# A change to a kernel

A Trainium2 kernel in raw Bass. Each change is traced through the code before it is run; then its result is given, and at the end why.

## The inputs

From the reference program:

~~~python
kernel_name = 'mk_macaron_d2_jaxref_r8_c2bab6'
~~~

The reference program's inputs, by name, type and shape:

~~~text
L0_attn_x: float32 [4, 1024, 128]
L0_attn_qkv_w: float32 [384, 128]
L0_attn_qkv_b: float32 [384]
L0_attn_proj_w: float32 [128, 128]
L0_attn_proj_b: float32 [128]
L0_ffn_W_r: float32 [128, 128]
L0_ffn_W_k: float32 [128, 128]
L0_ffn_W_v: float32 [128, 128]
L0_ffn_mu_r: float32 [128]
L0_ffn_mu_k: float32 [128]
L1_attn_Wq: float32 [128, 128]
L1_attn_bq: float32 [128]
L1_attn_Wk: float32 [128, 128]
L1_attn_bk: float32 [128]
L1_attn_Wv: float32 [128, 128]
L1_attn_bv: float32 [128]
L1_attn_Wo: float32 [128, 128]
L1_attn_bo: float32 [128]
L1_ffn_norm_scale: float32 [128]
L1_ffn_w_router: float32 [8, 128]
L1_ffn_w_up: float32 [8, 512, 128]
L1_ffn_w_down: float32 [8, 128, 256]
~~~

## The kernel

This version passes the check below. Parts that the changes do not touch are left out, as marked.

~~~python
from contextlib import ExitStack
from itertools import chain
import numpy as np
import concourse.bass as bass
from concourse import mybir
F32 = mybir.dt.float32
BF16 = mybir.dt.bfloat16
I32 = mybir.dt.int32
U32 = mybir.dt.uint32
ALU = mybir.AluOpType
ACT_FN = mybir.ActivationFunctionType
AX_X = mybir.AxisListType.X
P = 128
BATCH, SEQ, DIM = 4, 1024, 128
TOKENS = BATCH * SEQ
TILES = TOKENS // P
TPB = SEQ // P
BANK = 512
TPG = BANK // P
GROUPS = TILES // TPG
HEADS, HD = 16, 8
EXPERTS, TOPK, HIDDEN = 8, 2, 256
LN_EPS, RMS_EPS = 1e-5, 1e-6
SLOT_TILES = TOKENS * TOPK // P + EXPERTS - 1
SLOTS = SLOT_TILES * P
EXPERT_COLS = 2 * HIDDEN + HIDDEN // P * DIM
Q_PARTS = (0, 0, 1, 1, 0, 2)
K_PARTS = (0, 1, 0, 1, 2, 0)
QK_ROWS = len(Q_PARTS) * HD
MAX_ROWS = 2
MAX_SCORE = 60.0
STACK = 64
PAIRS = HEADS // 2
HEADS_PER_GROUP = 4
class Step:
    def __init__(self, issue):
        self.issue, self.raises = issue, []
    def then_inc(self, sem, by):
        self.raises.append((sem, by))
class Queue:
    def __init__(self):
        self.steps, self.registers = [], {}
    def put(self, issue):
        self.steps.append(Step(issue))
        return self.steps[-1]
    def issue_all(self, engine):
        for step in self.steps:
            instruction = step.issue(engine)
            for sem, by in step.raises:
                instruction.then_inc(sem, by)
    def only_if(self, flag, body):
        def issue(engine):
            with engine.If(engine.value_load(flag, min_val=0, max_val=1) != 0):
                body.issue_all(engine)
        self.put(issue)
    def wait_ge(self, *a):
        return self.put(lambda e: e.wait_ge(*a))
    def dma_start(self, *a, **k):
        return self.put(lambda e: e.dma_start(*a, **k))
    def indirect_dma_start(self, *a, **k):
        return self.put(lambda e: e.indirect_dma_start(*a, **k))
    def matmul(self, *a, **k):
        return self.put(lambda e: e.matmul(*a, **k))
    def load_offset(self, key, offset):
        def issue(e):
            self.registers[key] = e.value_load(offset, min_val=0, max_val=(EXPERTS - 1) * EXPERT_COLS)
        self.put(issue)
    def matmul_by_expert(self, out, stationary, moving, width, key, start=True, stop=True):
        return self.put(lambda e: e.matmul(out, stationary, moving[:, bass.ds(self.registers[key], width)],
                                           start=start, stop=stop))
    def transpose(self, *a, **k):
        return self.put(lambda e: e.transpose(*a, **k))
    def activation(self, *a, **k):
        return self.put(lambda e: e.activation(*a, **k))
    def memset(self, *a, **k):
        return self.put(lambda e: e.memset(*a, **k))
    def tensor_copy(self, *a, **k):
        return self.put(lambda e: e.tensor_copy(*a, **k))
    def tensor_scalar(self, *a, **k):
        return self.put(lambda e: e.tensor_scalar(*a, **k))
    def tensor_tensor(self, *a, **k):
        return self.put(lambda e: e.tensor_tensor(*a, **k))
    def scalar_tensor_tensor(self, *a, **k):
        return self.put(lambda e: e.scalar_tensor_tensor(*a, **k))
    def tensor_tensor_scan(self, *a, **k):
        return self.put(lambda e: e.tensor_tensor_scan(*a, **k))
    def tensor_reduce(self, *a, **k):
        return self.put(lambda e: e.tensor_reduce(*a, **k))
    def reciprocal(self, *a, **k):
        return self.put(lambda e: e.reciprocal(*a, **k))
    def bn_stats(self, *a, **k):
        return self.put(lambda e: e.bn_stats(*a, **k))
    def bn_aggr(self, *a, **k):
        return self.put(lambda e: e.bn_aggr(*a, **k))
class Program:
    def __init__(self, nc):
        self.sbuf_tensor, self.psum_tensor = nc.sbuf_tensor, nc.psum_tensor
        self.semaphore, self.dram_tensor = nc.semaphore, nc.dram_tensor
        self.tensor, self.vector, self.scalar, self.gpsimd, self.sync = (Queue() for _ in range(5))
    def build(self, nc):
        with nc.Block() as block:
            block.tensor(self.tensor.issue_all)
            block.vector(self.vector.issue_all)
            block.scalar(self.scalar.issue_all)
            block.gpsimd(self.gpsimd.issue_all)
            block.sync(self.sync.issue_all)
class Signal:
    def __init__(self, nc, ctx, name):
        self.sem, self.count, self.name = ctx.enter_context(nc.semaphore(name)), 0, name
    def after(self, instruction, by=1):
        instruction.then_inc(self.sem, by)
        self.count += by
        return (self, self.count)
def wait(engine, *marks):
    for mark in marks:
        if mark is not None:
            engine.wait_ge(mark[0].sem, mark[1])
class Ring:
    def __init__(self, banks):
        self.banks, self.free, self.n = list(banks), [None] * len(banks), -1
    def take(self):
        self.n = (self.n + 1) % len(self.banks)
        return self.n, self.banks[self.n], self.free[self.n]
    def narrow(self, engine, other, banks):
        wait(engine, *self.free)
        wait(other, *self.free)
        self.banks, self.free, self.n = list(banks), [None] * len(banks), -1
class Stage:
    def __init__(self, core, name):
        self.core, self.nc, self.name, self.ctx = core, core.nc, name, ExitStack()
        ctx = core.ctx
        self.pe = Signal(self.nc, ctx, f"{name}_pe")
        self.dve = Signal(self.nc, ctx, f"{name}_dve")
        self.act = Signal(self.nc, ctx, f"{name}_act")
        self.pool = Signal(self.nc, ctx, f"{name}_pool")
        self.dmas = []
    def sbuf(self, name, shape, dtype=F32):
        return self.ctx.enter_context(self.nc.sbuf_tensor(f"{self.name}_{name}", shape, dtype))
    def dma_signal(self, name):
        s = Signal(self.nc, self.core.ctx, f"{self.name}_{name}")
        self.dmas.append(s)
        return s
    def close(self):
        for engine in self.core.engines:
            for s in (self.pe, self.dve, self.act, self.pool, *self.dmas):
                if s.count:
                    wait(engine, (s, s.count))
        self.ctx.close()
PRODUCT, LONG_PRODUCT, OTHER = "uses the tensor engine", "fills the time of two such pieces", "uses others only"
class Side:
    def __init__(self):
        self.work = []
        self.rest = 0
    def add(self, work, first=False):
        one = [work, next(work)]
        self.work.insert(0 if first else len(self.work), one)
        return one
    def piece(self, one):
        try:
            one[1] = next(one[0])
        except StopIteration:
            self.work.remove(one)
    def run(self):
        products = 0
        for one in self.work[:2]:
            kind = one[1]
            if kind != OTHER:
                products += 1
                if self.rest or products > 1:
                    continue
            self.piece(one)
            if kind == LONG_PRODUCT:
                self.rest = 2
        self.rest = max(0, self.rest - 1)
    def finish(self, one):
        while one in self.work:
            self.piece(one)
    def finish_all(self):
        while self.work:
            self.finish(self.work[0])
class Core:
    def __init__(self, nc, ctx):
        self.nc, self.ctx = nc, ctx
        self.engines = (nc.tensor, nc.vector, nc.scalar, nc.gpsimd, nc.sync)
    def sbuf(self, name, shape, dtype=F32):
        return self.ctx.enter_context(self.nc.sbuf_tensor(name, shape, dtype))
def take_statistics(core, st, group, ready):
    wait(core.nc.vector, ready)
    for t in range(group * TPG, (group + 1) * TPG):
        m = st.dve.after(core.nc.vector.bn_stats(out=core.stats[:, t, :], in_=core.x[:, t, :]))
    wait(core.nc.vector, m)
    for t in range(group * TPG, (group + 1) * TPG):
        st.dve.after(core.nc.vector.bn_aggr(out=core.moments[:, t, :], in_=core.stats[:, t, :]))
def norm_factors(core, st, with_rms=False):
    nc = core.nc
    V = nc.vector
    var, std, fix = (st.sbuf(f"ln_{k}", [P, TILES]) for k in ("var", "std", "fix"))
    st.rstd = st.sbuf("rstd", [P, TILES])
    def chained(instruction):
        m = st.dve.after(instruction)
        wait(V, m)
        return m
    def inverse_root(m, out):
        wait(nc.scalar, m)
        m = st.act.after(nc.scalar.activation(std[:, :], var[:, :], ACT_FN.Sqrt))
        wait(V, m)
        chained(V.reciprocal(out, std[:, :]))
        chained(V.tensor_tensor(fix[:, :], var[:, :], out, ALU.mult))
        chained(V.tensor_tensor(fix[:, :], fix[:, :], out, ALU.mult))
        chained(V.tensor_scalar(fix[:, :], fix[:, :], -0.5, 1.5, ALU.mult, ALU.add))
        return chained(V.tensor_tensor(out, out, fix[:, :], ALU.mult))
# ... lines 212 to 214 left out
        st.scale_rms = st.sbuf("rms_scale", [P, TILES])
# ... lines 216 to 220 left out
def normalised(core, st, group, out, factors_ready, free=None):
    V = core.nc.vector
    wait(V, factors_ready, free)
    for i in range(TPG):
        t = group * TPG + i
        m = st.dve.after(V.tensor_scalar(out[:, i, :], core.x[:, t, :], core.moments[:, t, 0:1], st.rstd[:, t:t + 1],
                                         ALU.subtract, ALU.mult))
    return m
def to_channels(core, st, ring, source, ready, out, engine):
    nc = core.nc
    slot, bank, free = ring.take()
    wait(nc.tensor, free, ready)
    for i in range(TPG):
        m = nc.tensor.transpose(core.ps[:, bank, i * P:(i + 1) * P], source[:, i, :], core.ident[:, :])
# ... lines 235 to 242 left out
def channel_mix(core, name, w, mu_r, mu_k):
    nc = core.nc
    T, V, A, G = nc.tensor, nc.vector, nc.scalar, nc.gpsimd
    st = Stage(core, name)
    ring = Ring(range(8))
    m_factors = norm_factors(core, st)
    xt = st.sbuf("xt", [P, BATCH, 1 + SEQ])
    m_zero = st.pool.after(G.memset(xt[:, :, 0:1], 0.0))
    rest = st.sbuf("rest", [P, 2])
# ... lines 252 to 259 left out
    NB = 2
# ... lines 261 to 265 left out
        slot, bank, free = ring.take()
# ... lines 267 to 279 left out
    def normalise(g):
        if g < GROUPS:
            m_xn[g] = normalised(core, st, g, xn[:, g % NB, :, :], m_factors, m_xn_read.get(g - NB))
    def turn(g):
        if g < GROUPS:
            b, at = g // 2, (g % 2) * BANK
            m_xn_read[g], m_xt[g] = to_channels(core, st, ring, xn[:, g % NB, :, :], m_xn[g],
                                                xt[:, b, 1 + at:1 + at + BANK], "act")
# ... lines 288 to 290 left out
    for g in range(GROUPS):
        b, at = g // 2, (g % 2) * BANK
        turn(g + 1)
        slot, bank, free = ring.take()
# ... lines 295 to 301 left out
        slot, bank, free = ring.take()
        wait(T, free)
        for i in range(TPG):
            o = core.ps[:, bank, i * P:(i + 1) * P]
            T.matmul(o, xt[:, b, 1 + at + i * P:1 + at + (i + 1) * P], mixed[:, 0, :], start=True, stop=False)
            m = T.matmul(o, xt[:, b, at + i * P:at + (i + 1) * P], mixed[:, 1, :], start=False, stop=True)
        m = st.pe.after(m)
        wait(A, m, m_value_free.get(g - NB))
# ... lines 310 to 319 left out
def project_group(core, st, ring, heads_out, ready, group, weights, bias_rows, scratch, scratch_free):
    nc = core.nc
    T, V = nc.tensor, nc.vector
    slot, bank, free = ring.take()
# ... lines 324 to 328 left out
    m = ring.free[slot] = st.dve.after(V.tensor_copy(scratch, core.ps[:, bank, :]))
    yield PRODUCT
    slot, bank, free = ring.take()
    wait(T, free, m)
    for i in range(TPG):
        m = T.matmul(core.ps[:, bank, i * P:(i + 1) * P], scratch[:, i * P:(i + 1) * P], weights, start=True, stop=True)
    m_scratch = m = st.pe.after(m)
    xg = core.x[:, group * TPG:(group + 1) * TPG, :]
# ... lines 337 to 340 left out
    m_added = st.pool.after(nc.gpsimd.tensor_tensor(xg, xg, bias_rows[:, None, :].broadcast_to([P, TPG, DIM]), ALU.add))
    return m_read, m_scratch, m_added
def load_stacks(core, signal, parts, qk, stack):
    for s in range(2):
        for row, part in enumerate(K_PARTS if qk else Q_PARTS):
            src = parts[qk, part].rearrange("(r s d) t -> s d r t", s=2, d=HD)[s]
            rows = slice(s * STACK + row * HD, s * STACK + (row + 1) * HD)
            m = signal.after(core.nc.sync.dma_start(stack[rows, s, :, :] if qk else stack[rows, :, :], src), 16)
    return m
def softmax_attention(core, w, dram):
    nc = core.nc
    T, V, A, G, S = nc.tensor, nc.vector, nc.scalar, nc.gpsimd, nc.sync
    st = Stage(core, "attn")
    VW = HD + 1
    HALVES = SEQ // BANK
    LAG, NP = 2, 3
    HEAD_GROUPS = HEADS // HEADS_PER_GROUP
    SCORE_BANKS, PV_BANK, AUX_BANKS = ((0, 1), (2, 3), (4, 5)), 6, (7,)
    qs = st.sbuf("q_stack", [P, 2, PAIRS, SEQ], BF16)
    ks = st.sbuf("k_stack", [P, 2, 2, PAIRS, SEQ], BF16)
    v = st.sbuf("v", [P, 2, TPB, HEADS, VW])
    probs = st.sbuf("probs", [P, NP, HEADS_PER_GROUP * BANK])
    xn = st.sbuf("xn", [P, TPG, DIM])
    xt = st.sbuf("xt", [P, SEQ])
    t_cos, t_sin = (st.sbuf(k, [P, BANK]) for k in ("t_cos", "t_sin"))
    roped, square = (st.sbuf(k, [P, 2, BANK]) for k in ("roped", "square"))
    parts = st.sbuf("parts", [P, 2, 3, BANK], BF16)
    k_norms = st.sbuf("k_norms", [P, HALVES])
    k_top, k_of = st.sbuf("k_top", [P, 1]), st.sbuf("k_of", [P, HEADS])
    q_norm = st.sbuf("q_norm", [P, TPB, HEADS])
    upper, lower, width, neg_max = (st.sbuf(k, [P, HEADS, TPB]) for k in ("upper", "lower", "width", "neg_max"))
    lowest = st.sbuf("lowest", [P, 1])
    wide = st.sbuf("wide", [P, BATCH], I32)
    half_max = st.sbuf("half_max", [P, HEADS, TPB, HALVES])
    max_parts = st.sbuf("max_parts", [P, 2, P], BF16)
# ... lines 376 to 383 left out
    m_factors = norm_factors(core, st)
    wait(V, core.m_rope)
    def blank_stacks(buffer):
        ones = float(np.frombuffer(np.array([0x3F80, 0x3F80], np.uint16).tobytes(), np.float32)[0])
        def fill(rows, stacks, value):
            m = st.pool.after(G.memset(stacks[rows].rearrange("p r t -> p (r t)").bitcast(F32), value))
            wait(G, m)
            return m
        fill(slice(0, P), qs[:, buffer, :, :], 0.0)
        for s in range(2):
            fill(slice((1 - s) * STACK, (2 - s) * STACK), ks[:, buffer, s, :, :], 0.0)
            m = fill(slice(s * STACK + 32, (s + 1) * STACK), ks[:, buffer, s, :, :], ones)
        return m
    m_blank = {0: blank_stacks(0)}
    ring = Ring(range(8))
    own_head = core.own_block[:, :].rearrange("p (h c) -> p h c", c=HD + 1)[:, :, 0]
    m_stack_free, m_v_free = [None, None], [None, None]
    m_stack, m_v, m_max, m_xt = {}, {}, {}, {}
    m_xn_read, m_xt_read, m_squared, m_parts_stored = {}, None, [None, None], [None, None]
    m_norms = None
    def rows_in(b):
        for half in range(HALVES):
            g = HALVES * b + half
            m = normalised(core, st, g, xn[:, :, :], m_factors, m_xn_read.get(g - 1))
            yield PRODUCT
            wait(V, m_xt_read)
            m_xn_read[g], m_xt[b, half] = to_channels(core, st, ring, xn[:, :, :], m,
                                                      xt[:, half * BANK:(half + 1) * BANK], "dve")
    def project(b):
        turns = [(qk, half) for qk in range(2) for half in range(HALVES)]
        m_rotated, m_square = {}, {}
        def rotate(i):
            nonlocal m_xt_read
            qk, half = turns[i]
            cols = slice(half * BANK, (half + 1) * BANK)
            for which in range(2):
                yield LONG_PRODUCT
                slot, bank, free = ring.take()
                wait(T, free, m_xt[b, half])
                m = m_xt_read = st.pe.after(T.matmul(core.ps[:, bank, :], w["qk"][:, 2 * qk + which, :], xt[:, cols],
                                                     start=True, stop=True))
                wait(V, m, m_rotated.get(i - 1))
                table, dst = ((core.cos, t_cos), (core.sin, t_sin))[which]
                m = ring.free[slot] = st.dve.after(V.scalar_tensor_tensor(
                    dst[:, :], core.ps[:, bank, :], w["qk_bias"][:, 2 * qk + which:2 * qk + which + 1],
                    table[:, cols], ALU.add, ALU.mult))
            wait(G, m)
            m_rotated[i] = st.pool.after(G.tensor_tensor(roped[:, i % 2, :], t_cos[:, :], t_sin[:, :], ALU.add))
        def split(i):
            qk, half = turns[i]
            cols = slice(half * BANK, (half + 1) * BANK)
            k = i % 2
            wait(V, m_rotated[i], m_squared[k])
            m = m_square[i] = st.dve.after(V.tensor_tensor(square[:, k, :], roped[:, k, :], roped[:, k, :], ALU.mult))
            wait(V, m, m_parts_stored[k])
            for part in range(3):
                m = st.dve.after(V.tensor_copy(parts[:, k, part, :], roped[:, k, :]))
                wait(V, m)
                if part < 2:
                    m = st.dve.after(V.tensor_tensor(roped[:, k, :], roped[:, k, :], parts[:, k, part, :], ALU.subtract))
                    wait(V, m)
            wait(S, m, m_stack.get(b - 2))
            m_parts_stored[k] = parts_dma[k].after(
                S.dma_start(dram["parts"][b % 2, qk, :, :, cols].rearrange("k p t -> p k t"), parts[:, k, :, :]), 16)
        def norms(i):
            nonlocal m_norms
            qk, half = turns[i]
            k = i % 2
            slot, bank, free = ring.take()
            wait(T, free, m_square[i])
            if qk:
                m = m_squared[k] = st.pe.after(T.matmul(core.ps[:, bank, :], core.same_head[:, :], square[:, k, :],
                                                        start=True, stop=True))
                wait(V, m, m_norms)
                m_norms = ring.free[slot] = st.dve.after(V.tensor_reduce(k_norms[:, half:half + 1],
                                                                        core.ps[:, bank, :], AX_X, ALU.max))
                return
            for j in range(TPG):
                m = T.matmul(core.ps[:, bank, j * HEADS:(j + 1) * HEADS], square[:, k, j * P:(j + 1) * P], own_head,
                             start=True, stop=True)
            m = m_squared[k] = st.pe.after(m)
            wait(V, m)
            m_norms = ring.free[slot] = st.dve.after(V.tensor_copy(
                q_norm[:, half * TPG:(half + 1) * TPG, :].rearrange("p t h -> p (t h)"),
                core.ps[:, bank, 0:TPG * HEADS]))
        yield from rotate(0)
        for i in range(len(turns)):
            if i + 1 < len(turns):
                yield from rotate(i + 1)
            yield OTHER
            split(i)
            yield LONG_PRODUCT if turns[i][0] else PRODUCT
            norms(i)
            if i % HALVES == HALVES - 1:
                fill_stacks(b, turns[i][0])
    def values(b):
        nonlocal m_xt_read
        wait(V, m_v_one)
        for half in range(HALVES):
            yield LONG_PRODUCT
            slot, bank, free = ring.take()
            wait(T, free, m_xt[b, half])
            for i in range(TPG):
                at = half * BANK + i * P
                m = T.matmul(core.ps[:, bank, i * P:(i + 1) * P], xt[:, at:at + P], w["v"], start=True, stop=True)
            m_xt_read = m = st.pe.after(m)
            wait(V, m, m_v_free[b % 2])
            m_v[b] = ring.free[slot] = st.dve.after(V.tensor_tensor(
                v[:, b % 2, half * TPG:(half + 1) * TPG, :, 0:HD],
                core.ps[:, bank, :].rearrange("p (t h d) -> p t h d", t=TPG, h=HEADS),
                w["v_bias"].rearrange("p (h d) -> p h d", h=HEADS)[:, None, :, :].broadcast_to([P, TPG, HEADS, HD]),
                ALU.add))
    def fill_stacks(b, qk):
        wait(S, *m_parts_stored, m_stack_free[b % 2], m_blank[b % 2])
        m_stack[b] = load_stacks(core, stack_dma[b % 2], dram["parts"][b % 2], qk,
                                 (ks[:, b % 2, :, :, :] if qk else qs[:, b % 2, :, :]))
    def true_maxima(b):
        pe, dve = Signal(nc, core.ctx, f"max_pe{b}"), Signal(nc, core.ctx, f"max_dve{b}")
        products, reductions = Queue(), Queue()
        turns = [(pair, qt, s, half) for pair in range(PAIRS) for qt in range(TPB) for s in range(2)
                 for half in range(HALVES)]
        m_reduced = {}
        for i, (pair, qt, s, half) in enumerate(turns):
            rows = slice(s * STACK, s * STACK + QK_ROWS)
            bank = AUX_BANKS[i % len(AUX_BANKS)]
            wait(products, m_reduced.get(i - len(AUX_BANKS)))
            m = pe.after(products.matmul(core.ps[:, bank, :], qs[rows, b % 2, pair, qt * P:(qt + 1) * P],
                                         ks[rows, b % 2, s, pair, half * BANK:(half + 1) * BANK], start=True, stop=True))
            wait(reductions, m)
            m_reduced[i] = dve.after(reductions.tensor_reduce(half_max[:, 2 * pair + s, qt, half:half + 1],
                                                              core.ps[:, bank, :], AX_X, ALU.max))
        wait(reductions, m_reduced[len(turns) - 1])
        m = dve.after(reductions.tensor_reduce(
            neg_max[:, :, :].rearrange("p h q -> p (h q)"), half_max[:, :, :, :].rearrange("p h q k -> p (h q) k"),
            AX_X, ALU.max, negate=True))
        wait(products, m)
        return products, reductions
    def chained(instruction):
        m = st.dve.after(instruction)
        wait(V, m)
        return m
    def shifts(b):
        SAMPLE = BANK // (HEADS_PER_GROUP * TPB)
        yield PRODUCT
        wait(V, m_norms)
        chained(V.tensor_reduce(k_top[:, :], k_norms[:, :], AX_X, ALU.max))
        m = chained(V.tensor_scalar(k_of[:, :], own_head, k_top[:, 0:1], 1.0 / HD, ALU.mult, ALU.mult))
        slot, bank, free = ring.take()
        wait(T, free, m)
        m = st.pe.after(T.matmul(core.ps[:, bank, 0:HEADS], core.ones_f[:, :], k_of[:, :], start=True, stop=True))
        wait(V, m)
        ring.free[slot] = chained(V.tensor_tensor(
# ... lines 536 to 538 left out
        for s, first in ((s, first) for s in range(2) for first in range(0, PAIRS, HEADS_PER_GROUP)):
            yield PRODUCT
            slot, bank, free = ring.take()
            wait(T, free, m_stack[b])
# ... lines 543 to 561 left out
        slot, bank, free = ring.take()
# ... lines 563 to 567 left out
        products, reductions = true_maxima(b)
# ... lines 569 to 571 left out
        slot, bank, free = ring.take()
        m = st.pe.after(T.transpose(core.ps[:, bank, 0:P], neg_max[:, :, :].rearrange("p h q -> p (h q)"),
                                    core.ident[:, :]))
        wait(V, m, (max_store, max_store.count) if max_store.count else None)
        chained(V.tensor_copy(max_parts[:, 0, :], core.ps[:, bank, 0:P]))
        m = ring.free[slot] = st.dve.after(V.tensor_tensor(max_parts[:, 1, :], core.ps[:, bank, 0:P],
# ... lines 578 to 581 left out
        for s in range(2):
            first = s * STACK + QK_ROWS
            src = dram["maxima"][b].rearrange("k (r s j) q -> s k r (j q)", s=2, j=TPB)[s]
            m_max[b] = max_load.after(S.dma_start(qs[first:first + MAX_ROWS, b % 2, :, :], src), 16)
    def prepare(b, pause):
        yield from rows_in(b)
        yield from project(b)
        yield from values(b)
        for _ in range(pause):
            yield OTHER
        yield from shifts(b)
# ... lines 593 to 596 left out
    def scores_and_exp(n, b, group, half, kt):
        if kt == group == half == 0:
            wait(T, m_max[b])
        for e in range(2):
            k = (2 * n + e) % len(SCORE_BANKS)
            pair = 2 * group + e
            wait(T, slot_free[k])
            for s in range(2):
                m = T.matmul(core.ps[:, SCORE_BANKS[k][s], :], ks[:, b % 2, s, pair, kt * P:(kt + 1) * P],
                             qs[:, b % 2, pair, half * BANK:(half + 1) * BANK], start=True, stop=True)
            m = m_stack_free[b % 2] = st.pe.after(m)
            wait(A, m, m_pv.get(n - NP) if e == 0 else None)
            slot_free[k] = st.act.after(A.activation(
                probs[:, n % NP, 2 * e * BANK:2 * (e + 1) * BANK],
                core.ps[:, SCORE_BANKS[k][0]:SCORE_BANKS[k][1] + 1, :].rearrange("p a n -> p (a n)"), ACT_FN.Exp,
                scale=HD ** -0.5))
        m_exp[n] = slot_free[k]
    def weighted_sums(n, b, group, half, kt):
        wait(T, m_exp[n], *((m_v[b], pv_free[0]) if kt == 0 else ()))
        for j in range(HEADS_PER_GROUP):
            m = T.matmul(core.ps[32 * j:32 * j + VW, PV_BANK, :], v[:, b % 2, kt, HEADS_PER_GROUP * group + j, :],
                         probs[:, n % NP, j * BANK:(j + 1) * BANK], start=kt == 0, stop=kt == TPB - 1)
        m_pv[n] = m_v_free[b % 2] = st.pe.after(m)
        if kt == TPB - 1:
            side.add(divide(m_pv[n], b, group, half), first=True)
    def divide(m, b, group, half):
        k = (HALVES * group + half) % 2
        wait(V, m, m_sums_read[k])
        m = pv_free[0] = st.dve.after(V.tensor_copy(sums[:, k, :], core.ps[:, PV_BANK, :]))
        yield PRODUCT
        slot, bank, free = ring.take()
        wait(T, m, free)
# ... lines 629 to 633 left out
        m = st.dve.after(V.reciprocal(inv[:, k, :, :], got[:, :, :, HD]))
        wait(V, m, m_heads_read[half] if group == 0 else None)
        out = heads_out[:, half, :, group * 32:(group + 1) * 32].rearrange("p t (j d) -> p t j d", d=HD)
        m = ring.free[slot] = st.dve.after(V.tensor_tensor(
            out, got[:, :, :, 0:HD], inv[:, k, :, :, None].broadcast_to([P, TPG, HEADS_PER_GROUP, HD]), ALU.mult))
        if group == HEAD_GROUPS - 1:
            yield PRODUCT
            g = HALVES * b + half
            m_heads_read[half], m_scratch[0], m = yield from project_group(
                core, st, ring, heads_out[:, half, :, :], m, g, w["proj"], w["proj_bias"], scratch[:, :], m_scratch[0])
            yield OTHER
            yield OTHER
            take_statistics(core, st, g, m)
    for _ in prepare(0, 0):
        pass
    ring.narrow(T, V, AUX_BANKS)
    m_pv_zero = st.dve.after(V.memset(core.ps[:, PV_BANK, :], 0.0))
    wait(T, m_pv_zero)
    m_blank[1] = blank_stacks(1)
    side, ahead = Side(), None
    steps = [(b, group, half, kt) for b in range(BATCH) for group in range(HEAD_GROUPS) for half in range(HALVES)
             for kt in range(TPB)]
    for n in range(len(steps) + LAG):
        if n < len(steps):
            if steps[n][1:] == (0, 0, 0):
                side.finish(ahead)
                b = steps[n][0]
                ahead = side.add(prepare(b + 1, 10)) if b + 1 < BATCH else None
            scores_and_exp(n, *steps[n])
        if n >= LAG:
            weighted_sums(n - LAG, *steps[n - LAG])
        side.run()
    side.finish_all()
    st.close()
def experts(core, name, w, dram):
    nc = core.nc
    T, V, A, G, S = nc.tensor, nc.vector, nc.scalar, nc.gpsimd, nc.sync
    st = Stage(core, name)
    SCORE = 7
    ring = Ring(range(SCORE))
    m_factors = norm_factors(core, st, with_rms=True)
    xl, xr = st.sbuf("xl", [P, TILES, DIM]), st.sbuf("xr", [P, TILES, DIM])
    token_dma = st.dma_signal("token_store")
    rows = dram["tokens"].rearrange("(t p) c -> p t c", p=P)
    NX = 3
    xrt = st.sbuf("xrt", [P, NX, BANK])
    m_xl, m_xrt, m_score = {}, {}, {}
    def router(g):
        wait(T, m_xrt[g])
        for i in range(TPG):
            at = (g * TPG + i) * EXPERTS
            m = T.matmul(core.ps[:, SCORE, at:at + EXPERTS], xrt[:, g % NX, i * P:(i + 1) * P], w["router"],
                         start=True, stop=True)
        m_score[g] = st.pe.after(m)
    def normalise(g):
        if g < GROUPS:
            m_xl[g] = normalised(core, st, g, xl[:, g * TPG:(g + 1) * TPG, :], m_factors)
    normalise(0)
    normalise(1)
    for g in range(GROUPS):
        tiles = slice(g * TPG, (g + 1) * TPG)
        normalise(g + 2)
        wait(A, m_xl[g])
# ... lines 697 to 708 left out
    def wide(k, dtype=F32):
        return st.sbuf(k, N8, dtype)
    def bc(narrow):
        return narrow[:, :, None].broadcast_to(N8)
    def v_(instruction):
        m = st.dve.after(instruction)
        wait(V, m)
        return m
    score, key, scored2 = wide("score"), wide("key"), wide("scored2")
# ... lines 718 to 736 left out
    both = wide("both", BF16)
# ... lines 738 to 796 left out
    CHUNK = 16
# ... lines 798 to 803 left out
    CR, CT = [P, CHUNK, P], [P, CHUNK, SLOT_TILES]
    for k in range(TILES * TOPK // CHUNK):
# ... lines 806 to 815 left out
        m_weight = st.pool.after(G.tensor_tensor(tile_value[:, k % 2, :, 1, :], tile_hot[:, k % 2, :, :],
                                                 weight_c[:, :, None].broadcast_to(CT), ALU.mult))
        wait(T, m_row, m_weight, free_l if k == 0 else None)
        for i in range(CHUNK):
            n = k * CHUNK + i
# ... lines 821 to 839 left out
    NG, NB = 6, 3
# ... lines 841 to 847 left out
    XT, UP, HT, DOWN = (0, 1), (2, 3), (4, 5), (6, 7)
# ... lines 849 to 852 left out
    def gather(j):
        wait(G, m_xt.get(j - NG))
        m_g[j] = gather_dma[j % NG].after(G.indirect_dma_start(
            out=gathered[:, j % NG, :], out_offset=None, in_=dram["tokens"],
            in_offset=bass.IndirectOffsetOnAxis(ap=src_i[:, j:j + 1], axis=0)), 16)
    def turn(j):
        wait(T, m_g[j], m_gt.get(j - 2))
        m_xt[j] = st.pe.after(T.transpose(core.ps[:, XT[j % 2], 0:P], gathered[:, j % NG, :], core.ident[:, :]))
        wait(V, m_xt[j], m_up.get(j - NB))
        m_gt[j] = st.dve.after(V.tensor_copy(gt[:, j % NB, :], core.ps[:, XT[j % 2], 0:P]))
    def up(j):
        wait(T, m_gt[j], m_h.get(j - 2), m_silu.get(j - 2))
        bank = UP[j % 2]
        m_up[j] = st.pe.after(T.matmul_by_expert(core.ps[:, bank, :], gt[:, j % NB, :], w["all"], 2 * HIDDEN, j))
        wait(A, m_up[j], m_h.get(j - NB))
        m_silu[j] = st.act.after(A.activation(silu[:, j % NB, :], core.ps[:, bank, HIDDEN:2 * HIDDEN], ACT_FN.Silu))
        wait(V, m_silu[j], m_htp.get(j - NB))
        m_h[j] = st.dve.after(V.tensor_tensor(h[:, j % NB, :], core.ps[:, bank, 0:HIDDEN], silu[:, j % NB, :], ALU.mult))
    def turn_hidden(j):
        wait(T, m_h[j], m_ht.get(j - 2))
        bank = HT[j % 2]
        for k in range(2):
            m = T.transpose(core.ps[:, bank, k * P:(k + 1) * P], h[:, j % NB, k * P:(k + 1) * P], core.ident[:, :])
        m_htp[j] = st.pe.after(m)
        wait(A, m_htp[j], m_down.get(j - NB))
        m_ht[j] = st.act.after(A.activation(ht[:, j % NB, :], core.ps[:, bank, 0:HIDDEN], ACT_FN.Copy))
    def down(j):
        wait(T, m_ht[j], m_y.get(j - 2))
        bank = DOWN[j % 2]
        for k in range(2):
            m = T.matmul_by_expert(core.ps[:, bank, 0:DIM], ht[:, j % NB, k * P:(k + 1) * P],
                                   w["all"][:, 2 * HIDDEN + k * DIM:], DIM, j, start=k == 0, stop=k == 1)
        m_down[j] = st.pe.after(m)
        free = (scatter_dma[j % NG], scatter_dma[j % NG].count) if j >= NG else None
        wait(A, m_down[j], free)
        m_y[j] = st.act.after(A.activation(y[:, j % NG, :], core.ps[:, bank, 0:DIM], ACT_FN.Copy,
                                           scale=listed[:, 1, j:j + 1]))
    def scatter(j):
        wait(G, m_y[j])
        scatter_dma[j % NG].after(G.indirect_dma_start(
            out=dram["routed"], out_offset=bass.IndirectOffsetOnAxis(ap=dst_i[:, j:j + 1], axis=0),
            in_=y[:, j % NG, :], in_offset=None), 16)
    AHEAD = 4
# ... lines 896 to 920 left out
    NK = 4
# ... lines 922 to 936 left out
def linear_attention(core, w, dram):
    nc = core.nc
    T, V, A, G, S = nc.tensor, nc.vector, nc.scalar, nc.gpsimd, nc.sync
    st = Stage(core, "lin")
    VW, PAD = HD + 1, P // HEADS_PER_GROUP
    HEAD_GROUPS = HEADS // HEADS_PER_GROUP
    SCORE_BANKS, OUT_BANKS, AUX_BANKS = (0, 1, 2, 3), (4, 5), (6, 7)
    NQ, NS = 3, 5
# ... lines 945 to 950 left out
    xn, xt = st.sbuf("xn", [P, 2, TPG, DIM]), st.sbuf("xt", [P, 2, BANK])
    z, e, ln, rest = (st.sbuf(n, [P, 2, BANK]) for n in ("z", "e", "ln", "rest"))
    parts = st.sbuf("parts", [P, 2, 3, BANK], BF16)
    scores = st.sbuf("scores", [P, NS, BANK])
    state, update = st.sbuf("state", [P, 2, HEADS, VW]), st.sbuf("update", [P, 2, HEADS, VW])
# ... lines 956 to 962 left out
    def blank_stacks(n):
        G.memset(ks[:, n, :, :, :].rearrange("p s r t -> p (s r t)").bitcast(F32), 0.0)
        return st.pool.after(G.memset(qs[:, n, :, :].rearrange("p r t -> p (r t)").bitcast(F32), 0.0))
    m_blank = {0: blank_stacks(0)}
    for bank in OUT_BANKS:
# ... lines 968 to 977 left out
    m_xn_read, m_xt_read, m_rest_read, m_k_read, m_parts = {}, {}, {}, {}, {}
# ... lines 979 to 981 left out
    m_group_end = {}
    def prepare(g):
        n = g % NQ
        m = normalised(core, st, g, xn[:, g % 2, :, :], m_factors, m_xn_read.get(g - 2))
        yield PRODUCT
        wait(A, m_xt_read.get(g - 2))
        m_xn_read[g], m_xt = to_channels(core, st, ring, xn[:, g % 2, :, :], m, xt[:, g % 2, :], "act")
        yield PRODUCT
# ... lines 990 to 1003 left out
        slot, bank, free = ring.take()
# ... lines 1005 to 1008 left out
        m_xt_read[g] = m = st.pe.after(m)
# ... lines 1010 to 1015 left out
        engine, done = (G, V), (st.pool, st.dve)
# ... lines 1017 to 1026 left out
        for i in (1, 0):
            wait(engine[i], *m_rest[i])
            m = done[i].after(engine[i].tensor_tensor(rest[:, i, :], ln[:, i, :], rest[:, i, :], ALU.add))
            wait(V, m, m_group_end.get(g - NQ) if i == 0 else m_k_read.get(g - 2))
            m_value[i] = m_rest_read[g, i] = st.dve.after(V.scalar_tensor_tensor(
                dst[i], z[:, i, :], 0.0, rest[:, i, :], ALU.max, ALU.add))
            yield OTHER
        m_q[g] = m_value[0]
        def rounded(i, part):
            if part == 0:
                wait(A, (parts_dma[i], parts_dma[i].count) if parts_dma[i].count else None)
            wait(A, m_value[i])
            m_part[i] = st.act.after(A.activation(parts[:, i, part, :], rest[:, i, :] if part else dst[i], ACT_FN.Copy))
        def less(i, part):
            wait(engine[i], m_part[i], m_rest_read[g, i])
            m_value[i] = done[i].after(engine[i].tensor_tensor(
                rest[:, i, :], rest[:, i, :] if part else dst[i], parts[:, i, part, :], ALU.subtract))
        def stored(i):
            m_parts_made[g, i] = m_part[i]
            wait(S, m_part[i], m_stack.get(g - NQ))
            m_parts[g, i] = parts_dma[i].after(S.dma_start(dram["lin_parts"][n, i].rearrange("k p t -> p k t"),
                                                           parts[:, i, :, :]), 16)
# ... lines 1049 to 1053 left out
        slot, bank, free = ring.take()
# ... lines 1055 to 1076 left out
    def fill_stacks(g):
        wait(S, m_parts[g, 0], m_parts[g, 1], m_group_scored.get(g - NQ), m_blank[g % NQ])
        n = g % NQ
        for qk, stack in ((0, qs[:, n, :, :]), (1, ks[:, n, :, :, :])):
            m_stack[g] = load_stacks(core, stack_dma[n], dram["lin_parts"][n], qk, stack)
    m_masked, m_av, m_inter, m_state = {}, {}, {}, {}
    score_free, out_free = [None] * len(SCORE_BANKS), [None] * 2
    def own_scores(n, g, c, gr):
        bank = SCORE_BANKS[n % len(SCORE_BANKS)]
        wait(T, score_free[n % len(SCORE_BANKS)], m_stack[g] if c == gr == 0 else None)
        by_act = n % 2
        tokens = slice(c * P, (c + 1) * P)
# ... lines 1089 to 1097 left out
        engine = A if by_act else V
        wait(engine, m, m_av.get(n - NS))
        if by_act:
            m = st.act.after(A.activation(scores[:, n % NS, :], core.ps[:, bank, :], ACT_FN.Relu))
# ... lines 1102 to 1107 left out
    def weighted_sums(n, g, c, gr):
        u = g * TPG + c
        out = core.ps[:, OUT_BANKS[u % 2], gr * P:(gr + 1) * P]
        first = u % TPB == 0
        wait(T, out_free[u % 2] if gr == 0 else None, None if first else m_state[u], m_q[g])
        if not first:
            for j in range(HEADS_PER_GROUP):
                m = T.matmul(out[PAD * j:PAD * j + VW, :], state[:, u % 2, gr * HEADS_PER_GROUP + j, :],
                             q[:, g % NQ, c * P:(c + 1) * P], start=True, stop=False)
            m_inter[u] = st.pe.after(m)
        wait(T, m_masked[n], m_v[g])
        for j in range(HEADS_PER_GROUP):
            m = T.matmul(out[PAD * j:PAD * j + VW, :], v[:, g % NQ, c, gr * HEADS_PER_GROUP + j, :],
                         scores[:, n % NS, j * P:(j + 1) * P], start=first, stop=True)
        m_av[n] = m_group_end[g] = st.pe.after(m)
# ... lines 1123 to 1126 left out
        slot, bank, free = ring.take()
# ... lines 1128 to 1141 left out
    def finish(u, n):
        g, c = divmod(u, TPG)
        wait(V, m_av[n], m_sums_read.get(u - 2))
        m = out_free[u % 2] = st.dve.after(V.tensor_copy(sums[:, u % 2, :], core.ps[:, OUT_BANKS[u % 2], :]))
        yield PRODUCT
        slot, bank, free = ring.take()
        wait(T, m, free)
        for i in range(HEAD_GROUPS):
            mm = T.transpose(core.ps[:, bank, i * P:(i + 1) * P], sums[:, u % 2, i * P:(i + 1) * P], core.ident[:, :])
        m = m_sums_read[u] = st.pe.after(mm)
        got = core.ps[:, bank, :].rearrange("p (h c) -> p h c", c=PAD)
        wait(V, m)
        m = st.dve.after(V.reciprocal(inv[:, u % 2, :], got[:, :, HD]))
        wait(V, m, m_heads_read.get(g - 2))
        m = ring.free[slot] = st.dve.after(V.tensor_tensor(
            heads_out[:, g % 2, c, :].rearrange("p (h d) -> p h d", h=HEADS), got[:, :, 0:HD],
            inv[:, u % 2, :, None].broadcast_to([P, HEADS, HD]), ALU.mult))
        if c == TPG - 1:
            yield PRODUCT
            marks = yield from project_group(core, st, ring, heads_out[:, g % 2, :, :], m, g, w["qkvo"][:, 3, :],
                                             w["o_bias"], scratch[:, :], m_scratch[0])
            m_heads_read[g], m_scratch[0], m_added[g] = marks
            yield OTHER
            yield OTHER
            take_statistics(core, st, g, m_added[g])
# ... lines 1167 to 1176 left out
    LAG, START = 3, 1
    side, ahead = Side(), None
# ... lines 1179 to 1195 left out
def macaron_kernel(bass_nc, t, stages=6, first=0):
    nc = Program(bass_nc)
    with ExitStack() as ctx:
        core = Core(nc, ctx)
        S, V, G = nc.sync, nc.vector, nc.gpsimd
        core.x = core.sbuf("x", [P, TILES, DIM])
        core.ps = ctx.enter_context(nc.psum_tensor("ps", [P, 8, BANK], F32))
        load = Stage(core, "load")
        done = load.dma_signal("in")
        def loaded(name, shape, dtype=F32):
            buf = core.sbuf("c_" + name, shape, dtype)
            done.after(nc.scalar.dma_start(buf[:], t[name]), 16)
            return buf
# ... lines 1209 to 1213 left out
        core.ident = loaded("ident", [P, P])
        mix_w = loaded("mix_w", [P, 3, DIM])
        mus = loaded("mus", [P, 2])
        core.causal = loaded("causal", [P, P])
        core.own_block = loaded("own_block", [P, HEADS * (HD + 1)])
        core.head_in_4 = loaded("head_in_4", [P, HEADS_PER_GROUP])
        core.slot_tile = loaded("slot_tile", [P, SLOT_TILES])
        core.spare_row = loaded("spare_row", [P, SLOT_TILES])
        core.iota_p = loaded("iota_p", [P, P])
        core.lane1 = loaded("lane1", [P, 1])
        core.same_head = loaded("same_head", [P, P])
        core.rev_expert = loaded("rev_expert", [P, EXPERTS])
        core.number1 = loaded("number1", [P, TILES * TOPK])
# ... lines 1227 to 1236 left out
        core.before = core.sbuf("before_bf", [P, P], BF16)
        core.ones_bf = core.sbuf("ones_bf", [P, P], BF16)
        core.ones_f = core.sbuf("ones_f", [P, P])
        load.pool.after(G.memset(core.ones_f[:, :], 1.0))
        core.stats = core.sbuf("stats", [P, TILES, 6])
        core.moments = core.sbuf("moments", [P, TILES, 2])
        core.zeros = core.sbuf("zeros", [P, TILES * EXPERTS])
# ... lines 1244 to 1251 left out
        dram = {
            "parts": nc.dram_tensor("qk_parts", [2, 2, 3, P, SEQ], BF16, kind="Internal").ap(),
            "lin_parts": nc.dram_tensor("lin_qk_parts", [3, 2, 3, P, BANK], BF16, kind="Internal").ap(),
            "maxima": nc.dram_tensor("row_maxima", [BATCH, 2, P, P], BF16, kind="Internal").ap(),
            "tokens": nc.dram_tensor("tokens", [TOKENS, DIM], F32, kind="Internal").ap(),
            "routed": nc.dram_tensor("routed", [TOKENS * TOPK + SLOTS, DIM], F32, kind="Internal").ap(),
        }
        mix = [mix_w[:, i, :] for i in range(3)]
        with ExitStack() as rope_ctx:
            core.cos = rope_ctx.enter_context(nc.sbuf_tensor("cos", [P, SEQ], F32))
            core.sin = rope_ctx.enter_context(nc.sbuf_tensor("sin", [P, SEQ], F32))
# ... lines 1263 to 1273 left out
        with ExitStack() as late:
            expert_w = late.enter_context(nc.sbuf_tensor("expert_w", [P, EXPERTS, EXPERT_COLS], F32))
# ... lines 1276 to 1296 left out
def constants():
# ... lines 1298 to 1307 left out
    return {
        "cos": np.tile(cos.T, (HEADS, 1)).astype(f), "sin": np.tile((sin * sign).T, (HEADS, 1)).astype(f),
# ... lines 1310 to 1314 left out
        "slot_tile": np.tile(ar(SLOT_TILES, dtype=f), (P, 1)), "spare_row": spare.astype(f),
        "iota_p": np.tile(ar(P, dtype=f), (P, 1)), "lane1": ar(1, P + 1, dtype=f)[:, None],
        "number1": (ar(TILES * TOPK)[None, :] * P + ar(P)[:, None] + 1).astype(f),
        "same_head": (head[:, None] == head[None, :]).astype(f),
        "rev_expert": np.tile(ar(EXPERTS, 0, -1, dtype=f), (P, 1)),
    }
def layout(i):
# ... lines 1322 to 1324 left out
    a = {k: np.asarray(v) for k, v in i.items()}
    def cols(*ws):
        return c(np.stack([w.T for w in ws], axis=1))
    def rows(*bs):
        return c(np.broadcast_to(np.stack(bs)[None], (P, len(bs), DIM)))
# ... lines 1330 to 1344 left out
def kernel(**inputs):
    import concourse.bacc as _bacc
    from concourse.bass_utils import run_bass_kernel_spmd as _run
    nc = _bacc.Bacc("TRN2", target_bir_lowering=False, num_devices=1)
    arrays = {**layout(inputs), **constants()}
    t = {n: nc.dram_tensor("in_" + n, a.shape, mybir.dt.from_np(a.dtype), kind="ExternalInput").ap()
         for n, a in arrays.items()}
    t["out"] = nc.dram_tensor("out_0", (TOKENS, DIM), F32, kind="ExternalOutput").ap()
    macaron_kernel(nc, t)
    r = _run(nc, [{"in_" + n: a for n, a in arrays.items()}], core_ids=[0])
    return r.results[0]["out_0"].reshape(BATCH, SEQ, DIM)
~~~

## The check

Each version is built for the chip and then run in the instruction-level simulator with its race detector on. The run must end, and the outputs must be finite and agree with the reference within bounds. A version can fail by a data race, a semaphore race, a deadlock, NaN or inf, wrong values, a read of memory that it has not written, or a refusal by the build. The simulator fills memory that was never written with NaN and refuses most reads of bytes that still belong to an earlier tile.

## Change 1, to the kernel above

~~~diff
--- before.py
+++ after.py
@@ -146,11 +146,10 @@
                 if s.count:
                     wait(engine, (s, s.count))
         self.ctx.close()
-PRODUCT, LONG_PRODUCT, OTHER = "uses the tensor engine", "fills the time of two such pieces", "uses others only"
+PRODUCT, SAME_BANK, OTHER = "uses the tensor engine", "goes on with the bank of its last piece", "uses others only"
 class Side:
     def __init__(self):
         self.work = []
-        self.rest = 0
     def add(self, work, first=False):
         one = [work, next(work)]
         self.work.insert(0 if first else len(self.work), one)
@@ -161,17 +160,14 @@
         except StopIteration:
             self.work.remove(one)
     def run(self):
+        works = sorted(self.work, key=lambda one: one[1] != SAME_BANK)[:2]
         products = 0
-        for one in self.work[:2]:
-            kind = one[1]
-            if kind != OTHER:
+        for one in works:
+            if one[1] != OTHER:
                 products += 1
-                if self.rest or products > 1:
+                if products > 1:
                     continue
             self.piece(one)
-            if kind == LONG_PRODUCT:
-                self.rest = 2
-        self.rest = max(0, self.rest - 1)
     def finish(self, one):
         while one in self.work:
             self.piece(one)
@@ -353,6 +349,7 @@
     st = Stage(core, "attn")
     VW = HD + 1
     HALVES = SEQ // BANK
+    PAUSE = 6
     LAG, NP = 2, 3
     HEAD_GROUPS = HEADS // HEADS_PER_GROUP
     SCORE_BANKS, PV_BANK, AUX_BANKS = ((0, 1), (2, 3), (4, 5)), 6, (7,)
@@ -396,6 +393,7 @@
         return m
     m_blank = {0: blank_stacks(0)}
     ring = Ring(range(8))
+    PIECES = (slice(0, BANK // 2), slice(BANK // 2, BANK))
     own_head = core.own_block[:, :].rearrange("p (h c) -> p h c", c=HD + 1)[:, :, 0]
     m_stack_free, m_v_free = [None, None], [None, None]
     m_stack, m_v, m_max, m_xt = {}, {}, {}, {}
@@ -417,11 +415,14 @@
             qk, half = turns[i]
             cols = slice(half * BANK, (half + 1) * BANK)
             for which in range(2):
-                yield LONG_PRODUCT
+                yield PRODUCT
                 slot, bank, free = ring.take()
                 wait(T, free, m_xt[b, half])
-                m = m_xt_read = st.pe.after(T.matmul(core.ps[:, bank, :], w["qk"][:, 2 * qk + which, :], xt[:, cols],
-                                                     start=True, stop=True))
+                for piece in PIECES:
+                    if piece.start:
+                        yield SAME_BANK
+                    m = m_xt_read = st.pe.after(T.matmul(core.ps[:, bank, piece], w["qk"][:, 2 * qk + which, :],
+                                                         xt[:, cols][:, piece], start=True, stop=True))
                 wait(V, m, m_rotated.get(i - 1))
                 table, dst = ((core.cos, t_cos), (core.sin, t_sin))[which]
                 m = ring.free[slot] = st.dve.after(V.scalar_tensor_tensor(
@@ -449,11 +450,15 @@
             nonlocal m_norms
             qk, half = turns[i]
             k = i % 2
+            yield PRODUCT
             slot, bank, free = ring.take()
             wait(T, free, m_square[i])
             if qk:
-                m = m_squared[k] = st.pe.after(T.matmul(core.ps[:, bank, :], core.same_head[:, :], square[:, k, :],
-                                                        start=True, stop=True))
+                for piece in PIECES:
+                    if piece.start:
+                        yield SAME_BANK
+                    m = m_squared[k] = st.pe.after(T.matmul(core.ps[:, bank, piece], core.same_head[:, :],
+                                                            square[:, k, piece], start=True, stop=True))
                 wait(V, m, m_norms)
                 m_norms = ring.free[slot] = st.dve.after(V.tensor_reduce(k_norms[:, half:half + 1],
                                                                         core.ps[:, bank, :], AX_X, ALU.max))
@@ -472,18 +477,19 @@
                 yield from rotate(i + 1)
             yield OTHER
             split(i)
-            yield LONG_PRODUCT if turns[i][0] else PRODUCT
-            norms(i)
+            yield from norms(i)
             if i % HALVES == HALVES - 1:
                 fill_stacks(b, turns[i][0])
     def values(b):
         nonlocal m_xt_read
         wait(V, m_v_one)
         for half in range(HALVES):
-            yield LONG_PRODUCT
+            yield PRODUCT
             slot, bank, free = ring.take()
             wait(T, free, m_xt[b, half])
             for i in range(TPG):
+                if i == TPG // 2:
+                    yield SAME_BANK
                 at = half * BANK + i * P
                 m = T.matmul(core.ps[:, bank, i * P:(i + 1) * P], xt[:, at:at + P], w["v"], start=True, stop=True)
             m_xt_read = m = st.pe.after(m)
@@ -658,7 +664,7 @@
             if steps[n][1:] == (0, 0, 0):
                 side.finish(ahead)
                 b = steps[n][0]
-                ahead = side.add(prepare(b + 1, 10)) if b + 1 < BATCH else None
+                ahead = side.add(prepare(b + 1, PAUSE)) if b + 1 < BATCH else None
             scores_and_exp(n, *steps[n])
         if n >= LAG:
             weighted_sums(n - LAG, *steps[n - LAG])
~~~

### Trace

1. The hunks in diff order.
 - Constants: `LONG_PRODUCT` gives way to `SAME_BANK`; `self.rest` goes.
 - `Side.run`: sorts works with `SAME_BANK` first, takes two, and runs at most one non-`OTHER` piece.
 - `PAUSE = 6` and `PIECES` (columns 0:256 and 256:512) appear.
 - `rotate`: the q/k projection matmul becomes two column halves of one bank, with a yield between.
 - `norms`: becomes a generator; the `same_head` matmul is split in the same way.
 - `project`: calls `yield from norms(i)`.
 - `values`: yields after two of its four matmuls.
 - The prepare call passes `PAUSE` in place of 10.

2. Names and operands. `PIECES` is assigned beside `ring = Ring(range(8))`, before `prepare(0, 0)` runs. `PAUSE` is assigned before the step loop. `xt[:, cols][:, piece]` slices a slice: for half 1, piece 1 it is tokens 768:1024, 256 columns, matching the 256-column output `core.ps[:, bank, 256:512]`. Slicing an already sliced operand occurs in printed code too (`out[PAD * j:PAD * j + VW, :]`). `square[:, k, piece]` is likewise 128 x 256. Outputs are fp32 in one bank. No printed line uses `LONG_PRODUCT` after the diff; lines left out cannot be checked.

3. Does the second half's `start=True` destroy the first half? The Trainium skill's PSUM page says a first matmul clears the written-bits of the whole 2 KiB bank, not its data. Each half is a complete product with `start=True, stop=True`, and nothing accumulates onto columns 0:256 later. All 512 columns are therefore correct when read. In `values` the four 128-column products are each complete as well.

4. Does the reader wait for both halves? In `rotate`, `m` is assigned per piece: say pe counts 100, then 101, possibly with other products' counts between them. `wait(V, m, m_rotated.get(i - 1))` follows the loop, so it takes the second mark. All increments of `st.pe` come from the tensor engine, whose matmuls complete in program order by the TensorE page, so the later count implies the first half. `norms` waits on its second mark in the same way, and `values` marks after matmul 3.

5. The central question: after `ring.narrow(T, V, AUX_BANKS)` the ring holds bank 7 alone. At a `SAME_BANK` yield the bank has been taken but `ring.free[0]` still holds the previous user's mark. Another work that calls `ring.take()` then receives bank 7 with that stale mark. Can `divide` do so in the gap?
 Take works `[divide: PRODUCT, prepare: SAME_BANK]`. The sort key is False for prepare, so it comes first: products = 1 and its piece runs, issuing columns 256:512, the vector read and the new `ring.free[0]`. `divide` then gives products = 2 and is skipped. On the next run prepare stands at a `PRODUCT` or `OTHER`; divide is first, takes bank 7 and waits for the mark just set.
 Now the run in which prepare enters the gap: with `[prepare: PRODUCT]` alone it runs to `SAME_BANK`. With `[prepare: PRODUCT, other: PRODUCT]` the other is skipped. With divide at `OTHER`, its piece may run in the gap, and that piece is the printed pause or `take_statistics`, which touches `stats`, `moments` and `x`, no PSUM.

6. Can a work enter the gap by other doors? `side.add` runs `next(work)` at once. For `divide` that is the copy from `PV_BANK` 6 up to its first `yield PRODUCT`; for `prepare` it is `normalised`. Neither calls `take`. With `first=True`, divide is put ahead of a prepare at `SAME_BANK`, but the sort overrides list position; the sort covers all works before `[:2]`, so a third work cannot push it out.

7. `side.finish(ahead)` runs prepare's pieces back to back, so it closes its own gap. Divide has no `SAME_BANK` in its printed part; its printed takes are followed by `ring.free[slot]` before the next printed yield, except where lines 629-633, 324-328 and 337-340 are left out. `finish_all` comes when b = 3, where `ahead` is None, and prepare(3) was finished at the first step of batch 3. Only divides remain there.

8. Two gaps open at once? All `SAME_BANK` yields belong to prepare, and one prepare lives at a time, since `side.finish(ahead)` precedes the next `add`. In batch 0's preparation there is one generator over eight banks, so slots pass in sequence and nothing interleaves.

9. Do the main loop's instructions collide in the gap? `scores_and_exp` uses banks 0 to 5 and `weighted_sums` bank 6. The first half had waited for `free`, so the earlier vector reader of bank 7 is done; the second half needs no new wait. The vector engine enters bank 7 only after the second mark.

10. Reuse of `xt` and `square`. `rows_in` waits on `m_xt_read` before overwriting `xt`; inside one generator that variable already holds the second piece's mark, and `values` sets it after its last matmul. `split(i)` waits on `m_squared[k]` from `norms(i - 2)`, whose generator has run to its end by then: turn 2 waits on turn 0's mark, turn 3 on turn 1's.

11. Does the faster pace, without `rest` and with 6 pauses, capture marks too early? `values(b+1)` reads `m_v_free[(b+1) % 2]`, last set by batch b-1's final `weighted_sums`, issued at step 1 of batch b because LAG = 2. Before values there are two row pieces and over twenty project pieces, one per run, so the mark is final. `m_stack_free` was last set at batch b-1's last `scores_and_exp`, before the prepare was added. Pauses only space out issue; the `m_stack[b]` wait still guards `shifts`.

12. Can divide starve? It loses a run only to `SAME_BANK`, which is followed by `PRODUCT` or `OTHER`, after which divide stands first. A divide is added every 8 steps and its `m_sums_read[k]` is needed 16 steps later, so it is recorded in time. For deadlock: the extra matmuls wait on nothing new, and the sync queue's waits name marks issued earlier.

13. Weighing: the riskiest new access is the second half written to bank 7 after a yield, with a stale free mark in the ring. It is closed by `works = sorted(self.work, key=lambda one: one[1] != SAME_BANK)[:2]` together with `if products > 1: continue`. No fault remains in the printed lines; the residue is an unseen use of the removed name or an unseen yield. The forecast is a pass.

Verdict before the run: it passes the check (chance of passing: 92 in 100).

### Result

The version passed the check.

## Why change 1 passed

A near version failed with a data race:

~~~text
PsumBankConflict: PSUM bank conflict (core 0): DVE READ(ps) and the earlier PE WRITE(ps) both use PSUM bank 7, partitions 0-31, and nothing orders them: the earlier instruction is PE instruction #419 and engine DVE is only synchronized with PE instructions through #410.
Prior Instruction I-1159 :  PE Matmult out=[dt.float32@ps_set+3840:[[4096, 128], [1, 256]]] in=[dt.float32@attn_xt_set+768:[[1024, 128], [1, 256]], dt.float32@c_qk_w_set+128:[[512, 128], [1, 128]]] start_tensor_calc=True stop_tensor_calc=True tile_size=(128, 128) tile_position=(0, 0)  update:S[attn_pe]++1
[cut]
~~~

From that version to this one:

~~~diff
--- before.py
+++ after.py
@@ -147,9 +147,8 @@
                     wait(engine, (s, s.count))
         self.ctx.close()
-PRODUCT, LONG_PRODUCT, OTHER = "uses the tensor engine", "fills the time of two such pieces", "uses others only"
+PRODUCT, SAME_BANK, OTHER = "uses the tensor engine", "goes on with the bank of its last piece", "uses others only"
 class Side:
     def __init__(self):
         self.work = []
-        self.rest = 0
     def add(self, work, first=False):
         one = [work, next(work)]
@@ -162,15 +161,12 @@
             self.work.remove(one)
     def run(self):
+        works = sorted(self.work, key=lambda one: one[1] != SAME_BANK)[:2]
         products = 0
-        for one in self.work[:2]:
-            kind = one[1]
-            if kind != OTHER:
+        for one in works:
+            if one[1] != OTHER:
                 products += 1
-                if self.rest or products > 1:
+                if products > 1:
                     continue
             self.piece(one)
-            if kind == LONG_PRODUCT:
-                self.rest = 2
-        self.rest = max(0, self.rest - 1)
     def finish(self, one):
         while one in self.work:
@@ -425,5 +421,5 @@
                 for piece in PIECES:
                     if piece.start:
-                        yield PRODUCT
+                        yield SAME_BANK
                     m = m_xt_read = st.pe.after(T.matmul(core.ps[:, bank, piece], w["qk"][:, 2 * qk + which, :],
                                                          xt[:, cols][:, piece], start=True, stop=True))
@@ -461,5 +457,5 @@
                 for piece in PIECES:
                     if piece.start:
-                        yield PRODUCT
+                        yield SAME_BANK
                     m = m_squared[k] = st.pe.after(T.matmul(core.ps[:, bank, piece], core.same_head[:, :],
                                                             square[:, k, piece], start=True, stop=True))
@@ -494,5 +490,5 @@
             for i in range(TPG):
                 if i == TPG // 2:
-                    yield PRODUCT
+                    yield SAME_BANK
                 at = half * BANK + i * P
                 m = T.matmul(core.ps[:, bank, i * P:(i + 1) * P], xt[:, at:at + P], w["v"], start=True, stop=True)
~~~

The ring holds only bank 7 after `ring.narrow(T, V, AUX_BANKS)`, and `ring.free[slot]` is set only once the vector reader is issued. A yield between the halves in `rotate` therefore leaves the bank taken while the ring still shows the previous user's mark. Another work calling `ring.take()` there would get the same bank, unordered with the second half.

`works = sorted(self.work, key=lambda one: one[1] != SAME_BANK)[:2]` puts the half-done work first. `if products > 1: continue` then holds back any other tensor piece until the second half, the reader and the new mark are issued.

The near version yielded `PRODUCT` there and took works in list order, where `first=True` puts `divide` ahead. Its message shows the gap used. `ps_set+3840` is 7*512+256, so columns 256:512 of bank 7; `attn_xt_set+768` is tokens 768:1024; `c_qk_w_set+128` is index 1. That is `rotate`'s second half for q with the sine table, PE #419. The vector reader was synchronized only through #410. The message does not name its work; `divide` or its `project_group` is likely.

The rule comes from the message and the PSUM skill page: two engines on one bank and quadrant need an order.

The trace in hindsight. The forecast was right. Step 5 decided it: it named the stale mark on bank 7 and ran the sort against `divide`; step 6 closed the `first=True` door. One remark in step 5 is wrong, harmlessly: in the printed lines `divide` always stands before `prepare` in the list, and a `prepare` at `SAME_BANK` is sorted first, so `run` gives `divide` no `OTHER` piece inside the gap. The other steps hold. Recounted: before `values`, 2 row yields and 26 project yields (16 in `rotate`, 4 `OTHER`, 6 in `norms`), so "over twenty" stands; `m_sums_read[k]` does recur after 16 steps. Step 7 rests on left-out lines of `divide` and `project_group`, and step 2 on unseen uses of the removed name. The pass settles these doubts for the simulator run; other inputs and the chip were not run.

To carry over. When a piece of interleaved work yields between taking a shared PSUM bank and recording its new free mark, check that the scheduler runs no other piece that would take the same bank until that mark is set, including work inserted at the front of the list.
